# A change to a kernel

A Trainium2 kernel in Tile for eight cores. Each change is traced through the code before it is run; then its result is given, and at the end why.

## The reference

~~~python
import numpy as np
import jax
import jax.numpy as jnp
def _softmax(x, axis=-1):
    return jax.nn.softmax(x, axis=axis)
def _gelu(x):
    return jax.nn.gelu(x, approximate=True)
def _silu(x):
    return jax.nn.silu(x)
def _sigmoid(x):
    return jax.nn.sigmoid(x)
def _layernorm(x, axis=-1, eps=1e-05):
    m = jnp.mean(x, axis=axis, keepdims=True)
    v = jnp.var(x, axis=axis, keepdims=True)
    return (x - m) / jnp.sqrt(v + eps)
def _scatter_add(tgt, idx, src, axis=0):
    return tgt.at[idx].add(src)
def _segment_sum(src, seg, n):
    return jax.ops.segment_sum(src, seg, n)
kernel_name = 'mk_prb_d1_jaxref_r4_01d94d'
def setup_float32(seed: int=0):
    np.random.seed(seed)
    _w = jnp.asarray
    def _L0_attn_setup():
        import jax, jax.numpy as jnp
        import numpy as np
        B, N, E, H = (2, 512, 256, 8)
        HID = 256
        D = HID // H
        EPS = 1e-08
        def rms_norm(x, scale):
            rms = jnp.linalg.norm(x, axis=-1, keepdims=True) * x.shape[-1] ** (-0.5)
            return scale * (x / (rms + EPS))
        key = jax.random.key(0)
        ks = jax.random.split(key, 12)
        s = 0.02
        return {'x': jax.random.normal(ks[0], (B, N, E), jnp.float32), 'Wq': jax.random.normal(ks[1], (HID, E), jnp.float32) * s, 'bq': jnp.zeros((HID,), jnp.float32), 'Wk': jax.random.normal(ks[2], (HID, E), jnp.float32) * s, 'bk': jnp.zeros((HID,), jnp.float32), 'Wv': jax.random.normal(ks[3], (HID, E), jnp.float32) * s, 'bv': jnp.zeros((HID,), jnp.float32), 'Wu': jax.random.normal(ks[4], (HID, E), jnp.float32) * s, 'bu': jnp.zeros((HID,), jnp.float32), 'Wo': jax.random.normal(ks[5], (E, HID), jnp.float32) * s, 'bo': jnp.zeros((E,), jnp.float32), 'scale': jnp.ones((HID,), jnp.float32)}
    _L0_attn_in = _L0_attn_setup()
    def _L0_ffn_setup():
        import jax, jax.numpy as jnp
        import numpy as np
        B, T, D, E, H = (8, 512, 256, 8, 64)
        LN_EPS = 1e-05
        key = jax.random.key(0)
        ks = jax.random.split(key, 4)
        return {'x': jax.random.normal(ks[0], (B, T, D), dtype=jnp.float32), 'Wg': jax.random.normal(ks[1], (E, D), dtype=jnp.float32) * 0.02, 'ln_scale': jnp.ones((E, D), dtype=jnp.float32), 'ln_bias': jnp.zeros((E, D), dtype=jnp.float32), 'W1': jax.random.normal(ks[2], (E, D, H), dtype=jnp.float32) * 0.02, 'b1': jnp.zeros((E, H), dtype=jnp.float32), 'W2': jax.random.normal(ks[3], (E, H, D), dtype=jnp.float32) * 0.02, 'b2': jnp.zeros((E, D), dtype=jnp.float32)}
    _L0_ffn_in = _L0_ffn_setup()
    _d = {'L0_attn_x': _L0_attn_in['x'], 'L0_attn_Wq': _L0_attn_in['Wq'], 'L0_attn_bq': _L0_attn_in['bq'], 'L0_attn_Wk': _L0_attn_in['Wk'], 'L0_attn_bk': _L0_attn_in['bk'], 'L0_attn_Wv': _L0_attn_in['Wv'], 'L0_attn_bv': _L0_attn_in['bv'], 'L0_attn_Wu': _L0_attn_in['Wu'], 'L0_attn_bu': _L0_attn_in['bu'], 'L0_attn_Wo': _L0_attn_in['Wo'], 'L0_attn_bo': _L0_attn_in['bo'], 'L0_attn_scale': _L0_attn_in['scale'], 'L0_ffn_Wg': _L0_ffn_in['Wg'], 'L0_ffn_ln_scale': _L0_ffn_in['ln_scale'], 'L0_ffn_ln_bias': _L0_ffn_in['ln_bias'], 'L0_ffn_W1': _L0_ffn_in['W1'], 'L0_ffn_b1': _L0_ffn_in['b1'], 'L0_ffn_W2': _L0_ffn_in['W2'], 'L0_ffn_b2': _L0_ffn_in['b2']}
    _x0 = _d['L0_attn_x']
    _d['L0_attn_x'] = jax.random.normal(jax.random.fold_in(jax.random.key(0), 1), (2, 2048, 256), dtype=_x0.dtype)
    del _x0
    return _d
def reference_float32(L0_attn_x, L0_attn_Wq, L0_attn_bq, L0_attn_Wk, L0_attn_bk, L0_attn_Wv, L0_attn_bv, L0_attn_Wu, L0_attn_bu, L0_attn_Wo, L0_attn_bo, L0_attn_scale, L0_ffn_Wg, L0_ffn_ln_scale, L0_ffn_ln_bias, L0_ffn_W1, L0_ffn_b1, L0_ffn_W2, L0_ffn_b2):
    def _L0_attn_ref(x, Wq, bq, Wk, bk, Wv, bv, Wu, bu, Wo, bo, scale):
        import jax, jax.numpy as jnp
        import numpy as np
        B, N, E, H = (2, 512, 256, 8)
        HID = 256
        D = HID // H
        EPS = 1e-08
        def rms_norm(x, scale):
            rms = jnp.linalg.norm(x, axis=-1, keepdims=True) * x.shape[-1] ** (-0.5)
            return scale * (x / (rms + EPS))
        n = x.shape[-2]
        q = x @ Wq.T + bq
        u = x @ Wu.T + bu
        k = x @ Wk.T + bk
        v = x @ Wv.T + bv
        u = jax.nn.silu(u)
        v = jax.nn.silu(v)
        to_heads = lambda t: t.reshape(*t.shape[:-1], H, D).swapaxes(-3, -2)
        q, k, v = map(to_heads, (q, k, v))
        q = jax.nn.elu(q)
        k = jax.nn.elu(k)
        mask = jnp.tril(jnp.ones((n, n), q.dtype))
        energy = jnp.einsum('bhnd,bhmd->bhnm', q, k) * mask
        out = jnp.einsum('bhnm,bhmd->bhnd', energy, v)
        out = out.swapaxes(-3, -2).reshape(*x.shape[:-1], HID)
        out = rms_norm(out, scale)
        out = u * out
        return out @ Wo.T + bo
    def _L0_ffn_ref(x, Wg, ln_scale, ln_bias, W1, b1, W2, b2):
        import jax, jax.numpy as jnp
        import numpy as np
        B, T, D, E, H = (8, 512, 256, 8, 64)
        LN_EPS = 1e-05
        Bs, Ts, Ds = x.shape
        xt = x.reshape(Bs * Ts, Ds)
        logits = xt @ Wg.T
        top1 = jnp.argmax(logits, axis=-1)
        mu = jnp.mean(xt, axis=-1, keepdims=True)
        var = jnp.mean(jnp.square(xt - mu), axis=-1, keepdims=True)
        xhat = (xt - mu) * jax.lax.rsqrt(var + LN_EPS)
        n_experts = Wg.shape[0]
        def body(y, p):
            s_e, b_e, w1, bb1, w2, bb2, eid = p
            h = jax.nn.gelu((xhat * s_e + b_e) @ w1 + bb1, approximate=False)
            out = h @ w2 + bb2
            mask = (top1 == eid)[:, None].astype(out.dtype)
            return (y + mask * out, None)
        y0 = jnp.zeros_like(xt)
        y, _ = jax.lax.scan(body, y0, (ln_scale, ln_bias, W1, b1, W2, b2, jnp.arange(n_experts)))
        return y.reshape(Bs, Ts, Ds)
    x = L0_attn_x
    xn = _layernorm(x, axis=-1)
    x = x + _L0_attn_ref(xn, L0_attn_Wq, L0_attn_bq, L0_attn_Wk, L0_attn_bk, L0_attn_Wv, L0_attn_bv, L0_attn_Wu, L0_attn_bu, L0_attn_Wo, L0_attn_bo, L0_attn_scale) + _L0_ffn_ref(xn, L0_ffn_Wg, L0_ffn_ln_scale, L0_ffn_ln_bias, L0_ffn_W1, L0_ffn_b1, L0_ffn_W2, L0_ffn_b2)
    return x
_drawn_inputs = setup_float32
def setup_float32(seed=0):
    import zlib
    import numpy as np
    out = dict(_drawn_inputs(seed))
    spreads = {'L0_attn_bq': (0.0, 0.596),
     'L0_attn_bk': (0.0, 0.1),
     'L0_attn_bv': (0.0, 0.1),
     'L0_attn_bu': (0.0, 0.446),
     'L0_attn_bo': (0.0, 0.1),
     'L0_attn_scale': (1.0, 0.6),
     'L0_ffn_ln_scale': (1.0, 0.6),
     'L0_ffn_ln_bias': (0.0, 2.0),
     'L0_ffn_b1': (0.0, 0.8),
     'L0_ffn_b2': (0.0, 0.1)}
    factors = {}
    for name, (base, spread) in spreads.items():
        noise = np.random.default_rng([zlib.crc32(name.encode()), seed]).standard_normal(out[name].shape)
        drawn = base * np.exp(spread * noise) if base else spread * noise
        out[name] = jnp.asarray(drawn.astype(out[name].dtype))
    for name, factor in factors.items():
        out[name] = (out[name] * factor).astype(out[name].dtype)
    return out
def setup_inputs():
    return {k: jnp.asarray(v).astype(jnp.bfloat16) for k, v in setup_float32(0).items()}
def reference(**inputs):
    out = reference_float32(**{k: v.astype(jnp.float32) for k, v in inputs.items()})
    return jax.tree.map(lambda v: v.astype(jnp.bfloat16), out)
~~~

## The kernel

This version passes the check below. Lines that stand in the diff are not repeated here, as marked.

~~~python
import concourse.bass as bass
from concourse import mybir
from concourse.masks import make_identity
from concourse.replica_groups import get_cc_xor_peer_info
BF = mybir.dt.bfloat16
F32 = mybir.dt.float32
ENG = mybir.EngineType
ACT = mybir.ActivationFunctionType
OP = mybir.AluOpType
AX = mybir.AxisListType
PSUM = bass.MemoryType.PSUM
BIG = -1.0e30
def input_shard_spec():
    return {"L0_attn_x": ("core_a", ("core_b", "hbm"), None)}
def kernel(tc, ins, outs):
    nc = tc.nc
    out = outs[0]
# ... lines 18 to 91 stand in the diff
            xn = T("xn", [128, 4, 256])
            xT = T("xT", [128, 2, 512])
# ... lines 94 to 102 stand in the diff
                    for h in range(2):
                        nc.tensor.transpose(p[:, h, blk(a)], w[n][:, a, blk(h)], ident[:])
                return p
            def xtrans(src, pr):
                p = tpt([128, 2, 256])
                for i in range(2):
# ... lines 109 to 207 stand in the diff
                        p = get_cc_xor_peer_info(arm.logical, r ^ s)
                        cc.remote_dma(
# ... lines 210 to 225 stand in the diff
                            for j in range(4):
                                js = slice(32 * j, 32 * j + 32)
# ... lines 228 to 237 stand in the diff
                def attend(pr):
                    for i in range(2):
                        for g in range(2):
                            for j in range(4):
                                nc.tensor.matmul(
                                    po[pr][32 * j : 32 * j + 32, g, blk(i)],
# ... lines 244 to 278 stand in the diff
                for t in range(4):
                    nc.vector.scalar_tensor_tensor(lg[:, t], sw[:], mv[:, t, 0:1], pl[:, t], OP.mult, OP.add)
                mx = T("mx", [128, 4], F32)
                oh = T("oh", [128, 4, 8])
                bc = lambda a: a[:, :, None].to_broadcast([128, 4, 8])
                tie = T("tie", [128, 4, 8], F32)
                for e in range(8):
                    nc.gpsimd.memset(tie[:, :, e], float(8 - e))
                nc.vector.tensor_reduce(mx[:], lg[:], AX.X, OP.max)
                nc.vector.tensor_tensor(lg[:], lg[:], bc(mx), OP.is_equal)
# ... lines 289 to 362 stand in the diff
                def experts_out(pr):
                    p = mm([128, 2, 256])
                    for i in range(2):
                        t = 2 * pr + i
                        for m in range(4):
# ... lines 368 to 383 stand in the diff
                    for arm in tc.SwitchCoreId([ENG.Pool, ENG.SP], n=128):
                        r = arm.logical % 8
                        if r:
                            p = get_cc_xor_peer_info(arm.logical, r)
                            for t in ts:
                                cc.remote_dma(
                                    recv[:, t, r - 1, :], res[:, t], remote_sem=cc.sems[t],
                                    pid=p.peer_pid, routing_id=p.peer_routing_id, dma_engine_mask=p.peer_dma_mask,
                                )
                        else:
                            for t in ts:
                                cc.wait_inc(cc.sems[t], 3 * 16 + 4 * 8, acquire=[recv[:, t]])
                            for t in ts:
# ... lines 397 to 408 stand in the diff
~~~

## The check

Each version is built for the chip and then run in the instruction-level simulator with its race detector on. The run must end, and the outputs must be finite and agree with the reference within bounds. A version can fail by a data race, a semaphore race, a deadlock, NaN or inf, wrong values, a read of memory that it has not written, or a refusal by the build. The simulator fills memory that was never written with NaN and refuses most reads of bytes that still belong to an earlier tile. Tile gives a tile its slot at its first write; tiles of one tag take their slots in the order in which the code first writes them, while other ready work may be reordered; a deadlock over slots is found when the kernel is built.

## Change 1, to the kernel above

~~~diff
--- before.py
+++ after.py
@@ -18,74 +18,64 @@
     I = {k.replace("L0_", ""): v for k, v in ins.items()}
     with (
         tc.sbuf_pool(name="sb", bufs=1) as sb,
-        tc.tile_pool(name="tp", bufs=2, space=PSUM) as tp,
-        tc.tile_pool(name="mm", bufs=4, space=PSUM) as mmp,
+        nc.allow_low_precision(reason="sums of 3 or 4 terms, rounded once to bf16"),
+        tc.tile_pool(name="mm", bufs=6, space=PSUM) as mmp,
         tc.tile_pool(name="oo", bufs=1, space=PSUM) as oop,
     ):
         T = lambda name, shape, dt=BF: sb.tile(shape, dt, name=name)
         mm = lambda shape, dt=F32: mmp.tile(shape, dt, name="mm")
-        tpt = lambda shape, dt=BF: tp.tile(shape, dt, name="tp")
+        tpt = lambda shape: mm(shape, BF)
         blk = lambda i: slice(i * 128, (i + 1) * 128)
+        cols = lambda pr: slice(pr * 256, pr * 256 + 256)
+        pair = lambda pr: slice(2 * pr, 2 * pr + 2)
         xs = T("xs", [128, 4, 256])
         xv = I["attn_x"].rearrange("b (t p) d -> p (b t) d", p=128)
         nc.sync.dma_start(out=xs[:, 0:2], in_=xv[:, 0:2])
-        nc.scalar.dma_start(out=xs[:, 2:4], in_=xv[:, 2:4])
+        nc.sync.dma_start(out=xs[:, 2:4], in_=xv[:, 2:4])
         w = {}
-        for n, eng in (("Wk", nc.sync), ("Wv", nc.scalar), ("Wq", nc.sync), ("Wu", nc.sync), ("Wo", nc.sync)):
+        for n in ("Wk", "Wv", "Wq", "Wu"):
             w[n] = T("w_" + n, [128, 2, 256])
-            eng.dma_start(out=w[n][:], in_=I["attn_" + n].rearrange("(a p) e -> p a e", p=128))
+            nc.sync.dma_start(out=w[n][:], in_=I["attn_" + n].rearrange("(a p) e -> p a e", p=128))
         w1 = T("w1", [128, 2, 8, 64])
         for h in range(2):
             nc.sync.dma_start(out=w1[:, h], in_=I["ffn_W1"][:, blk(h), :].rearrange("e p c -> p e c"))
+        w["Wo"] = T("w_Wo", [128, 2, 256])
+        nc.sync.dma_start(out=w["Wo"][:], in_=I["attn_Wo"].rearrange("(a p) e -> p a e", p=128))
         w2 = T("w2", [128, 4, 256])
         nc.sync.dma_start(out=w2[:], in_=I["ffn_W2"].rearrange("e h d -> (e h) d").rearrange("(m p) d -> p m d", p=128))
         man = tc.manual_schedule(engines={ENG.PE, ENG.DVE, ENG.Activation, ENG.Pool})
-        col = tc.collective
-        sin = T("sin", [128, 3, 256])
+        sin = T("sin", [128, 3, 64])
         recv = T("recv", [128, 4, 7, 256])
         with man:
-            nc.gpsimd.memset(sin[:], 0.0)
             ones = T("ones", [128, 512])
             nc.vector.memset(ones[:], 1.0)
-            eps = T("eps", [128, 1], F32)
-            nc.vector.memset(eps[:], 1e-5)
-            half = T("half", [128, 4], F32)
+            half = T("half", [128, 2], F32)
             nc.vector.memset(half[:], 0.5)
+            nhalf = T("nhalf", [128, 4], F32)
+            nc.vector.memset(nhalf[:], -0.5)
+            bm = T("bm", [128, 256])
+            nc.vector.memset(bm[:], 0.0)
+            sm = T("sm", [128, 256])
+            nc.vector.memset(sm[:], 0.0)
+            b2 = T("b2", [128, 256])
+            nc.vector.memset(b2[:], 0.0)
+            nc.vector.memset(sin[:], 0.0)
+            ohT = T("ohT", [128, 512])
+            nc.vector.memset(ohT[:], 1.0)
+            mneg = T("mneg", [128, 8, 64])
+            nc.vector.memset(mneg[:], 0.0)
+            pre = T("pre", [128, 1], F32)
+            nc.scalar.activation(pre[:], ones[:, 0:1], ACT.Exp)
             ident = T("ident", [128, 128])
             make_identity(nc, ident[:])
-            sma = T("sma", [4, 256])
-            for row, n in enumerate(("attn_bk", "attn_bq", "attn_bu", "attn_scale")):
-                nc.gpsimd.dma_start(out=sma[row : row + 1, :], in_=I[n][None, :])
-            bv = T("bv", [1, 256])
-            nc.gpsimd.dma_start(out=bv[:], in_=I["attn_bv"][None, :])
-            smb = T("smb", [28, 256])
-            nc.gpsimd.dma_start(out=smb[0:8, :], in_=I["ffn_Wg"][:, :])
-            nc.gpsimd.dma_start(out=smb[8:16, :], in_=I["ffn_ln_scale"][:, :])
-            nc.gpsimd.dma_start(out=smb[16:24, :], in_=I["ffn_ln_bias"][:, :])
-            nc.gpsimd.dma_start(out=smb[24:28, 0:128], in_=I["ffn_b1"].rearrange("(m e) h -> m (e h)", m=4))
-            b2 = T("b2", [9, 256])
-            nc.gpsimd.dma_start(out=b2[0:8, :], in_=I["ffn_b2"][:, :])
-            nc.gpsimd.dma_start(out=b2[8:9, :], in_=I["attn_bo"][None, :])
-            bmask = T("bmask", [128, 128])
-            b4 = lambda a: a.rearrange("p (a b) -> p a b", b=32)
-            nc.gpsimd.affine_select(
-                out=b4(bmask[:]), in_=b4(ones[:, 0:128]),
-                pattern=[[-32, 4], [0, 32]], compare_op=OP.is_ge, fill=0.0, base=0, channel_multiplier=1,
-            )
-            nc.gpsimd.affine_select(
-                out=b4(bmask[:]), in_=b4(bmask[:]),
-                pattern=[[32, 4], [0, 32]], compare_op=OP.is_ge, fill=0.0, base=31, channel_multiplier=-1,
-            )
-            cmask = T("cmask", [128, 128])
-            def causal(dst, src, n):
-                nc.gpsimd.affine_select(
-                    out=dst, in_=src, pattern=[[0, n], [1, 128]] if n > 1 else [[1, 128]],
-                    compare_op=OP.is_ge, fill=0.0, base=0, channel_multiplier=-1,
-                )
-            causal(cmask[:], ones[:, 0:128], 1)
-            p = tpt([128, 512], F32)
-            for _ in range(5):
-                nc.tensor.matmul(p[:], lhsT=ones[:, 0:128], rhs=ones[:], start=True, stop=True)
+            for row, n in enumerate(("attn_bk", "attn_bq", "attn_bu", "attn_bv")):
+                nc.gpsimd.dma_start(out=bm[row : row + 1, :], in_=I[n][None, :])
+            po = [oop.tile([128, 2, 256], F32, name=f"o{pr}") for pr in range(2)]
+            def warm(k, n=512):
+                for _ in range(k):
+                    nc.tensor.matmul(
+                        po[1][:].rearrange("p a b -> p (a b)")[:, 0:n], lhsT=ones[:, 0:128], rhs=ones[:, 0:n], start=True, stop=True
+                    )
             st = T("st", [128, 4, 6], F32)
             mv = T("mv", [128, 4, 2], F32)
             rstd = T("rstd", [128, 4], F32)
@@ -94,9 +84,6 @@
             xnT = T("xnT", [128, 2, 512])
             xhT = T("xhT", [128, 2, 512])
             wT = {n: T("wT_" + n, [128, 2, 256]) for n in ("Wk", "Wv", "Wq", "Wu", "Wo")}
-            def stats(t):
-                nc.vector.bn_stats(out=st[:, t], in_=xs[:, t])
-                nc.vector.bn_aggr(out=mv[:, t], in_=st[:, t])
             def wtrans(n):
                 p = tpt([128, 2, 256])
                 for a in range(2):
@@ -109,99 +96,137 @@
                     for h in range(2):
                         nc.tensor.transpose(p[:, h, blk(i)], src[:, 2 * pr + i, blk(h)], ident[:])
                 return p
-            half_cols = lambda pr: slice(pr * 256, pr * 256 + 256)
-            pair = lambda pr: slice(2 * pr, 2 * pr + 2)
-            for t in range(4):
-                stats(t)
-                if t % 2:
-                    pr = t // 2
-                    nc.scalar.activation(rstd[:, pair(pr)], mv[:, pair(pr), 1], ACT.Sqrt, bias=eps[:])
-                    p = xtrans(xs, pr)
-                    nc.scalar.copy(xT[:, :, half_cols(pr)], p[:])
-            for pr in range(2):
-                nc.vector.reciprocal(rstd[:, pair(pr)], rstd[:, pair(pr)])
-                for t in range(2 * pr, 2 * pr + 2):
+            def stats(pr):
+                for t in (2 * pr, 2 * pr + 1):
+                    nc.vector.bn_stats(out=st[:, t], in_=xs[:, t])
+                for t in (2 * pr, 2 * pr + 1):
+                    nc.vector.bn_aggr(out=mv[:, t], in_=st[:, t])
+                nc.gpsimd.tensor_scalar(rstd[:, pair(pr)], mv[:, pair(pr), 1], 1e-5, None, OP.add)
+                nc.gpsimd.tensor_tensor(rstd[:, pair(pr)], rstd[:, pair(pr)], nhalf[:, 0:2], OP.pow)
+            def normal(pr):
+                for t in (2 * pr, 2 * pr + 1):
                     nc.vector.tensor_scalar(xn[:, t], xs[:, t], mv[:, t, 0:1], rstd[:, t : t + 1], OP.subtract, OP.mult)
+            warm(4)
+            px = [xtrans(xs, 0)]
+            warm(1)
+            px.append(xtrans(xs, 1))
+            warm(1)
+            stats(0)
+            stats(1)
+            pk_ = wtrans("Wk")
+            nc.scalar.copy(xT[:, :, cols(0)], px[0][:])
+            nc.scalar.copy(wT["Wk"][:], pk_[:])
+            pv_ = wtrans("Wv")
+            warm(1)
+            normal(0)
+            p0 = xtrans(xn, 0)
+            nc.scalar.copy(wT["Wv"][:], pv_[:])
+            nc.scalar.copy(xnT[:, :, cols(0)], p0[:])
+            pq_ = wtrans("Wq")
+            warm(1)
+            normal(1)
+            p1 = xtrans(xn, 1)
+            nc.vector.tensor_copy(xnT[:, :, cols(1)], p1[:])
+            nc.scalar.copy(wT["Wq"][:], pq_[:])
+            for row, n, k in ((0, "attn_scale", 1), (8, "ffn_Wg", 8), (16, "ffn_ln_scale", 8), (24, "ffn_ln_bias", 8)):
+                nc.gpsimd.dma_start(out=sm[row : row + k, :], in_=I[n][None, :] if k == 1 else I[n][:, :])
+            nc.gpsimd.dma_start(out=sm[32:36, 0:128], in_=I["ffn_b1"].rearrange("(m e) h -> m (e h)", m=4))
+            nc.gpsimd.dma_start(out=b2[0:8, :], in_=I["ffn_b2"][:, :])
+            nc.gpsimd.dma_start(out=b2[8:9, :], in_=I["attn_bo"][None, :])
+            cmask = T("cmask", [128, 128])
+            def causal(dst, src, n):
+                nc.gpsimd.affine_select(
+                    out=dst, in_=src, pattern=[[0, n], [1, 128]] if n > 1 else [[1, 128]],
+                    compare_op=OP.is_ge, fill=0.0, base=0, channel_multiplier=-1,
+                )
+            causal(cmask[:], ones[:, 0:128], 1)
             rstd2 = T("rstd2", [128, 4], F32)
             nmr2 = T("nmr2", [128, 4], F32)
             nc.gpsimd.tensor_tensor(rstd2[:], rstd[:], rstd[:], OP.mult)
             nc.gpsimd.tensor_tensor(rstd2[:], rstd2[:], mv[:, :, 1], OP.mult)
-            pk_ = wtrans("Wk")
-            nc.scalar.copy(wT["Wk"][:], pk_[:])
-            pv_ = wtrans("Wv")
-            nc.scalar.copy(wT["Wv"][:], pv_[:])
-            nc.scalar.activation(rstd2[:], rstd2[:], ACT.Sqrt, bias=eps[:])
-            for pr in range(2):
-                p = xtrans(xn, pr)
-                nc.vector.tensor_copy(xnT[:, :, half_cols(pr)], p[:])
-            smT = T("smT", [128, 2, 4], F32)
-            p = tpt([128, 2, 4])
-            for h in range(2):
-                nc.tensor.transpose(p[:, h], sma[:, blk(h)], ident[0:4, 0:4])
-            nc.vector.tensor_copy(smT[:], p[:])
-            bk_, bq_, bu_, sc_ = ([smT[:, g, c : c + 1] for g in range(2)] for c in range(4))
-            pq_ = wtrans("Wq")
-            nc.scalar.copy(wT["Wq"][:], pq_[:])
+            nc.gpsimd.tensor_scalar(rstd2[:], rstd2[:], 1e-5, None, OP.add)
+            nc.gpsimd.tensor_tensor(rstd2[:], rstd2[:], nhalf[:], OP.pow)
+            nc.gpsimd.tensor_tensor(rstd2[:], rstd2[:], rstd[:], OP.mult)
+            xh = T("xh", [128, 4, 256])
+            for t in range(4):
+                nc.gpsimd.tensor_scalar(xh[:, t], xs[:, t], mv[:, t, 0:1], rstd2[:, t : t + 1], OP.subtract, OP.mult)
+            nc.gpsimd.affine_select(
+                out=mneg[0:8], in_=mneg[0:8], pattern=[[1, 8], [0, 64]], compare_op=OP.is_equal, fill=BIG, base=0,
+                channel_multiplier=-1,
+            )
             kT = T("kT", [128, 2, 512])
             qT = T("qT", [128, 2, 512])
-            def project(n, g):
-                p = mm([128, 512])
-                for h in range(2):
-                    nc.tensor.matmul(p[:], lhsT=wT[n][:, h, blk(g)], rhs=xnT[:, h], start=h == 0, stop=h == 1)
+            uT = T("uT", [128, 2, 512])
+            v = T("v", [128, 4, 256])
+            kk = T("kk", [128, 4, 256])
+            def project(n, pr, row):
+                p = mm([128, 2, 256])
+                for g in range(2):
+                    nc.tensor.matmul(p[:, g], lhsT=bm[:, blk(g)], rhs=ident[:, row : row + 1].to_broadcast([128, 256]), start=True, stop=False)
+                    for h in range(2):
+                        nc.tensor.matmul(p[:, g], lhsT=wT[n][:, h, blk(g)], rhs=xnT[:, h, cols(pr)], start=False, stop=h == 1)
                 return p
-            def elu1(n, bias, g, eng):
-                p = project(n, g)
-                e = sb.tile([128, 512], F32, name=f"elu_{n}{g}")
-                nc.scalar.activation(e[:], p[:], ACT.Exp, bias=bias[g])
-                eng.tensor_scalar(e[:], e[:], 1.0, -1.0, OP.min, OP.add)
-                return p, e
-            def elu2(pe, bias, dst, g):
-                nc.vector.scalar_tensor_tensor(dst[:, g], pe[0][:], bias[g], pe[1][:], OP.add, OP.max)
-            v = T("v", [128, 4, 256])
-            th = T("th", [128, 4, 256])
-            kk = T("kk", [128, 4, 256])
+            def eexp(p, name):
+                e = sb.tile([128, 2, 256], F32, name=name)
+                nc.scalar.activation(e[:], p[:], ACT.Exp)
+                return e
+            def elu(p, e, dst, pr):
+                nc.vector.tensor_scalar(e[:], e[:], 1.0, -1.0, OP.min, OP.add)
+                nc.vector.tensor_tensor(dst[:, :, cols(pr)], e[:], p[:], OP.max)
             def vproj(pr):
                 p = mm([128, 2, 256])
                 for i in range(2):
-                    for h in range(2):
-                        nc.tensor.matmul(p[:, i], lhsT=xnT[:, h, blk(2 * pr + i)], rhs=wT["Wv"][:, h], start=h == 0, stop=False)
-                    nc.tensor.matmul(p[:, i], lhsT=ones[0:1, 0:128], rhs=bv[:], start=False, stop=True)
-                nc.scalar.activation(th[:, pair(pr)], p[:], ACT.Tanh, scale=0.5)
+                    nc.tensor.matmul(p[:, i], lhsT=ident[:, 3:4].to_broadcast([128, 128]), rhs=bm[:], start=True, stop=False)
+                    for h in range(2):
+                        nc.tensor.matmul(p[:, i], lhsT=xnT[:, h, blk(2 * pr + i)], rhs=wT["Wv"][:, h], start=False, stop=h == 1)
                 return p
-            def silu2(p, pr):
-                nc.vector.scalar_tensor_tensor(v[:, pair(pr)], th[:, pair(pr)], 1.0, p[:], OP.add, OP.mult)
+            def tanh(p, name):
+                th = T(name, [128, 2, 256])
+                nc.scalar.activation(th[:], p[:], ACT.Tanh, scale=0.5)
+                return th
+            def silu2(dst, p, th):
+                nc.vector.scalar_tensor_tensor(dst, th[:], 1.0, p[:], OP.add, OP.mult)
             def ktrans(pr):
                 p = tpt([128, 2, 256])
                 for i in range(2):
                     for g in range(2):
                         nc.tensor.transpose(p[:, i, blk(g)], kT[:, g, blk(2 * pr + i)], ident[:])
                 nc.scalar.copy(kk[:, pair(pr)], p[:])
-            for g in range(2):
-                elu2(elu1("Wk", bk_, g, nc.vector), bk_, kT, g)
-            pv = [vproj(pr) for pr in range(2)]
-            for pr in range(2):
-                silu2(pv[pr], pr)
+            pk0 = project("Wk", 0, 0)
+            ek0 = eexp(pk0, "ek0")
+            pk1 = project("Wk", 1, 0)
+            ek1 = eexp(pk1, "ek1")
+            elu(pk0, ek0, kT, 0)
+            pv0 = vproj(0)
+            tv0 = tanh(pv0, "tv0")
+            elu(pk1, ek1, kT, 1)
+            pv1 = vproj(1)
+            tv1 = tanh(pv1, "tv1")
+            silu2(v[:, pair(0)], pv0, tv0)
+            pq0 = project("Wq", 0, 1)
+            ktrans(0)
+            eq0 = eexp(pq0, "eq0")
+            silu2(v[:, pair(1)], pv1, tv1)
+            pq1 = project("Wq", 1, 1)
+            ktrans(1)
+            eq1 = eexp(pq1, "eq1")
             pu_ = wtrans("Wu")
-            qe = [elu1("Wq", bq_, g, nc.gpsimd) for g in range(2)]
-            for pr in range(2):
-                ktrans(pr)
-            S = T("S", [128, 256])
-            L = T("L", [128, 4, 256])
-            def state(n, po):
-                for g in range(2):
-                    for t in range(n):
-                        nc.tensor.matmul(po[:, blk(g)], lhsT=kk[:, t, blk(g)], rhs=v[:, t, blk(g)], start=t == 0, stop=t == n - 1)
-            def mask_state(dst, po, n):
-                nc.vector.tensor_tensor(
-                    dst.rearrange("p (n c) -> p n c", n=n), po.rearrange("p (n c) -> p n c", n=n),
-                    bmask[:, None, :].to_broadcast([128, n, 128]), OP.mult,
-                )
-            with col(replica_groups=[list(range(8))], shared_outs=[sin[:], recv[:]], sems=5) as cc:
-                pS = mm([128, 256])
-                state(4, pS[:])
-                mask_state(S[:], pS[:], 2)
-                for g in range(2):
-                    elu2(qe[g], bq_, qT, g)
+            nc.scalar.copy(wT["Wu"][:], pu_[:])
+            nc.scalar.copy(xT[:, :, cols(1)], px[1][:])
+            elu(pq0, eq0, qT, 0)
+            S = T("S", [128, 64])
+            P = T("P", [128, 3, 2, 32])
+            with tc.collective(replica_groups=[list(range(8))], shared_outs=[sin[:], recv[:]], sems=5) as cc:
+                ps = mm([128, 4, 2, 32])
+                for t in range(4):
+                    for g in range(2):
+                        for j in range(4):
+                            c = slice(g * 128 + 32 * j, g * 128 + 32 * j + 32)
+                            nc.tensor.matmul(
+                                ps[32 * j : 32 * j + 32, t, g], lhsT=kk[:, t, c], rhs=v[:, t, c],
+                                start=t == 0 and g == 0, stop=t == 3 and g == 1,
+                            )
+                nc.vector.tensor_reduce(S[:], ps[:].rearrange("p t g c -> p (g c) t"), AX.X, OP.add)
                 for arm in tc.SwitchCoreId([ENG.Pool], n=128):
                     r = arm.logical % 8
                     for s in range(r + 1, (r // 4) * 4 + 4):
@@ -210,16 +235,10 @@
                             sin[:, r % 4, :], S[:], remote_sem=cc.sems[4],
                             pid=p.peer_pid, routing_id=p.peer_routing_id, dma_engine_mask=p.peer_dma_mask,
                         )
-                    if r % 4:
-                        cc.wait_inc(cc.sems[4], 16 * (r % 4), acquire=[sin[:]])
-                nc.scalar.copy(wT["Wu"][:], pu_[:])
-                pL = mm([128, 2, 256])
-                for n in (1, 2):
-                    state(n, pL[:, n - 1])
-                mask_state(L[:, 1:3].rearrange("p n c -> p (n c)"), pL[:].rearrange("p n c -> p (n c)"), 4)
+                nc.vector.tensor_copy(P[:], ps[:, 0:3])
+                elu(pq1, eq1, qT, 1)
                 em = T("em", [128, 2, 4, 4, 128])
-                po = [oop.tile([128, 2, 256], F32, name=f"o{pr}") for pr in range(2)]
-                def energies(pr):
+                def energies(pr, nact):
                     ps = [mm([128, 2, 2, 128]) for _ in range(4)]
                     for i in range(2):
                         for g in range(2):
@@ -228,10 +247,10 @@
                                 ts = blk(2 * pr + i)
                                 nc.tensor.matmul(ps[j][:, i, g], lhsT=kT[js, g, ts], rhs=qT[js, g, ts], start=True, stop=True)
                     f = lambda j: ps[j][:].rearrange("p i g n -> p (i g) n")
-                    for j in (2, 3):
+                    for j in range(4 - nact, 4):
                         nc.scalar.copy(em[:, pr, j], f(j))
                         causal(em[:, pr, j], em[:, pr, j], 4)
-                    for j in (0, 1):
+                    for j in range(4 - nact):
                         nc.vector.tensor_tensor(
                             em[:, pr, j], f(j), cmask[:, None, :].to_broadcast([128, 4, 128]), OP.mult
                         )
@@ -244,35 +263,38 @@
                                     lhsT=v[:, 2 * pr + i, g * 128 + 32 * j : g * 128 + 32 * j + 32],
                                     rhs=em[:, pr, j, 2 * i + g], start=i == 0 and g == 0, stop=False,
                                 )
-                    for i in range(2):
-                        t = 2 * pr + i
-                        if t:
-                            for g in range(2):
-                                nc.tensor.matmul(
-                                    po[pr][:, g, blk(i)], lhsT=L[:, t, blk(g)], rhs=qT[:, g, blk(t)], start=False, stop=False
-                                )
-                energies(0)
-                pL3 = mm([128, 256])
-                state(3, pL3[:])
-                mask_state(L[:, 3], pL3[:], 2)
-                uT = T("uT", [128, 2, 512])
-                for g in range(2):
-                    p = project("Wu", g)
-                    nc.scalar.activation(uT[:, g], p[:], ACT.Silu, bias=bu_[g])
-                smbT = T("smbT", [128, 2, 24])
+                def states(pr, st, n0, stop):
+                    for g in range(2):
+                        for j in range(4):
+                            js = slice(32 * j, 32 * j + 32)
+                            nc.tensor.matmul(
+                                po[pr][js, g, 128 * n0 : 256], lhsT=st(js, g), rhs=qT[js, g, pr * 256 + 128 * n0 : pr * 256 + 256],
+                                start=False, stop=stop and g == 1,
+                            )
+                local = lambda t: (lambda js, g: P[js, t, g])
+                pu0 = project("Wu", 0, 2)
+                tu0 = tanh(pu0, "tu0")
+                energies(0, 2)
+                smT = T("smT", [128, 2, 36])
+                scl = T("scl", [128, 2], F32)
                 b1T = T("b1T", [128, 4], F32)
-                p = tpt([128, 2, 28])
+                pm = tpt([128, 2, 128])
                 for h in range(2):
-                    r = 28 if h == 0 else 24
-                    nc.tensor.transpose(p[:, h, 0:r], smb[0:r, blk(h)], ident[0:r, 0:r])
-                nc.vector.tensor_copy(smbT[:], p[:, :, 0:24])
-                nc.vector.tensor_copy(b1T[:], p[:, 0, 24:28])
+                    nc.tensor.transpose(pm[:, h], sm[:, blk(h)], ident[:])
+                nc.vector.tensor_copy(smT[:], pm[:, :, 0:36])
+                nc.vector.tensor_copy(b1T[:], pm[:, 0, 32:36])
+                nc.vector.tensor_copy(scl[:], pm[:, :, 0])
+                silu2(uT[:, :, cols(0)], pu0, tu0)
                 pl = mm([128, 5, 8])
                 for h in range(2):
-                    nc.tensor.matmul(pl[:, 4], lhsT=ones[:, 0:128], rhs=smbT[:, h, 0:8], start=h == 0, stop=h == 1)
+                    nc.tensor.matmul(pl[:, 4], lhsT=ones[:, 0:128], rhs=smT[:, h, 8:16], start=h == 0, stop=h == 1)
                 for t in range(4):
                     for h in range(2):
-                        nc.tensor.matmul(pl[:, t], lhsT=xT[:, h, blk(t)], rhs=smbT[:, h, 0:8], start=h == 0, stop=h == 1)
+                        nc.tensor.matmul(pl[:, t], lhsT=xT[:, h, blk(t)], rhs=smT[:, h, 8:16], start=h == 0, stop=h == 1)
+                attend(0)
+                states(0, local(0), 1, False)
+                pu1 = project("Wu", 1, 2)
+                tu1 = tanh(pu1, "tu1")
                 sw = T("sw", [128, 8], F32)
                 nc.vector.tensor_scalar(sw[:], pl[:, 4], -1.0, None, OP.mult)
                 lg = T("lg", [128, 4, 8], F32)
@@ -289,74 +311,64 @@
                 nc.vector.tensor_tensor(lg[:], lg[:], tie[:], OP.mult)
                 nc.vector.tensor_reduce(mx[:], lg[:], AX.X, OP.max)
                 nc.vector.tensor_tensor(oh[:], lg[:], bc(mx), OP.is_equal)
-                attend(0)
-                energies(1)
-                ohT = T("ohT", [9, 512])
-                nc.gpsimd.memset(ohT[:], 1.0)
-                mneg = T("mneg", [8, 8, 64])
-                nc.gpsimd.memset(mneg[:], 0.0)
-                nc.gpsimd.affine_select(
-                    out=mneg[:], in_=mneg[:], pattern=[[1, 8], [0, 64]], compare_op=OP.is_equal, fill=BIG, base=0,
-                    channel_multiplier=-1,
-                )
-                nc.vector.reciprocal(rstd2[:], rstd2[:])
-                nc.vector.tensor_tensor(rstd2[:], rstd2[:], rstd[:], OP.mult)
-                nc.vector.scalar_tensor_tensor(nmr2[:], mv[:, :, 0], -1.0, rstd2[:], OP.mult, OP.mult)
-                xh = T("xh", [128, 4, 256])
+                energies(1, 2)
+                silu2(uT[:, :, cols(1)], pu1, tu1)
                 w1s = T("w1s", [128, 2, 8, 64])
-                for t in range(4):
-                    nc.gpsimd.tensor_scalar(xh[:, t], xs[:, t], rstd2[:, t : t + 1], nmr2[:, t : t + 1], OP.mult, OP.add)
                 for h in range(2):
-                    nc.gpsimd.tensor_tensor(w1s[:, h], w1[:, h], smbT[:, h, 8:16, None].to_broadcast([128, 8, 64]), OP.mult)
+                    nc.gpsimd.tensor_tensor(w1s[:, h], w1[:, h], smT[:, h, 16:24, None].to_broadcast([128, 8, 64]), OP.mult)
                 for pr in range(2):
                     p = xtrans(xh, pr)
-                    nc.scalar.copy(xhT[:, :, half_cols(pr)], p[:])
-                attend(1)
+                    nc.scalar.copy(xhT[:, :, cols(pr)], p[:])
                 p = tpt([8, 512])
                 for t in range(4):
                     nc.tensor.transpose(p[:, blk(t)], oh[:, t], ident[:])
                 nc.vector.tensor_copy(ohT[0:8], p[:])
+                attend(1)
+                states(1, local(0), 0, False)
+                states(1, local(1), 0, False)
+                states(1, local(2), 1, False)
                 pb = mm([128, 4])
                 for e in range(8):
                     for h in range(2):
                         nc.tensor.matmul(
                             pb[64 * (e % 2) : 64 * (e % 2) + 64, e // 2 : e // 2 + 1],
-                            lhsT=w1[:, h, e], rhs=smbT[:, h, 16 + e : 17 + e], start=h == 0, stop=h == 1,
+                            lhsT=w1[:, h, e], rhs=smT[:, h, 24 + e : 25 + e], start=h == 0, stop=h == 1,
                         )
                 b1e = T("b1e", [128, 4], F32)
                 nc.vector.tensor_tensor(b1e[:], pb[:], b1T[:], OP.add)
-                pw = wtrans("Wo")
-                for g in range(2):
-                    nc.vector.tensor_scalar(wT["Wo"][:, g], pw[:, g], sc_[g], None, OP.mult)
-                sp = T("sp", [128, 256])
-                nc.vector.tensor_tensor(sp[:], sin[:, 0], sin[:, 1], OP.add)
-                nc.vector.tensor_tensor(sp[:], sp[:], sin[:, 2], OP.add)
                 hT = T("hT", [128, 4, 512])
                 for m in range(4):
                     p = mm([128, 512])
                     for h in range(2):
                         nc.tensor.matmul(p[:], lhsT=w1s[:, h, 2 * m : 2 * m + 2], rhs=xhT[:, h], start=h == 0, stop=False)
-                    nc.tensor.matmul(p[:], lhsT=mneg[:, 2 * m : 2 * m + 2], rhs=ohT[0:8], start=False, stop=True)
+                    nc.tensor.matmul(p[:], lhsT=mneg[:, 2 * m : 2 * m + 2], rhs=ohT[:], start=False, stop=True)
                     nc.scalar.activation(hT[:, m], p[:], ACT.Gelu, bias=b1e[:, m : m + 1])
+                pw = wtrans("Wo")
+                for g in range(2):
+                    nc.vector.tensor_scalar(wT["Wo"][:, g], pw[:, g], scl[:, g : g + 1], 0.5, OP.mult, OP.mult)
+                for arm in tc.SwitchCoreId([ENG.Pool], n=128):
+                    r = arm.logical % 8
+                    if r % 4:
+                        cc.wait_inc(cc.sems[4], 16 * (r % 4), acquire=[sin[:]])
+                sp = T("sp", [128, 2, 32])
+                nc.vector.tensor_reduce(sp[:].rearrange("p g c -> p (g c)"), sin[:].rearrange("p r c -> p c r"), AX.X, OP.add)
                 sq = T("sq", [128, 2, 2, 256])
                 uo = T("uo", [128, 2, 2, 256])
                 rr = [T(f"rr{pr}", [128, 2], F32) for pr in range(2)]
-                rs = T("rs", [128, 4, 256], F32)
                 res = T("res", [128, 4, 256])
+                mean = T("mean", [128, 1])
+                nc.gpsimd.memset(mean[:], 1.0 / 256.0)
                 def earlier(pr):
-                    for g in range(2):
-                        nc.tensor.matmul(
-                            po[pr][:, g], lhsT=sp[:, blk(g)], rhs=qT[:, g, half_cols(pr)], start=False, stop=g == 1
-                        )
+                    states(pr, lambda js, g: sp[js, g], 0, True)
                     nc.scalar.activation(sq[:, pr], po[pr][:], ACT.Square)
-                    nc.vector.tensor_tensor(uo[:, pr], po[pr][:], uT[:, :, half_cols(pr)], OP.mult)
+                    nc.vector.tensor_tensor(uo[:, pr], po[pr][:], uT[:, :, cols(pr)], OP.mult)
                 def rms(pr):
                     p = mm([128, 2])
                     for i in range(2):
                         for g in range(2):
-                            nc.tensor.matmul(p[:, i : i + 1], lhsT=sq[:, pr, g, blk(i)], rhs=ones[:, 0:1], start=g == 0, stop=g == 1)
+                            nc.tensor.matmul(p[:, i : i + 1], lhsT=sq[:, pr, g, blk(i)], rhs=mean[:], start=g == 0, stop=g == 1)
                     r = rr[pr]
-                    nc.vector.tensor_scalar(r[:], p[:], 1.0 / 256.0, None, OP.mult)
+                    nc.vector.tensor_copy(r[:], p[:])
                     nc.gpsimd.tensor_tensor(r[:], r[:], half[:, 0:2], OP.pow)
                     nc.vector.tensor_scalar(r[:], r[:], 2e-8, None, OP.add)
                     nc.vector.reciprocal(r[:], r[:])
@@ -368,16 +380,18 @@
                             nc.tensor.matmul(p[:, i], lhsT=hT[:, m, blk(t)], rhs=w2[:, m], start=m == 0, stop=False)
                         nc.tensor.matmul(p[:, i], lhsT=ohT[:, blk(t)], rhs=b2[:], start=False, stop=False)
                         nc.tensor.matmul(p[:, i], lhsT=ident[:], rhs=xs[:, t], start=False, stop=True)
-                    nc.scalar.copy(rs[:, pair(pr)], p[:])
-                def final(pr):
+                    return p
+                def final(pr, rs):
                     p = mm([128, 2, 256])
+                    y = T(f"y{pr}", [128, 2, 256], F32)
                     for i in range(2):
                         t = 2 * pr + i
                         for g in range(2):
                             nc.tensor.matmul(p[:, i], lhsT=uo[:, pr, g, blk(i)], rhs=wT["Wo"][:, g], start=g == 0, stop=g == 1)
                     for i in range(2):
                         t = 2 * pr + i
-                        nc.vector.scalar_tensor_tensor(res[:, t], p[:, i], rr[pr][:, i : i + 1], rs[:, t], OP.mult, OP.add)
+                        nc.scalar.mul(y[:, i], p[:, i], rr[pr][:, i : i + 1])
+                        nc.vector.tensor_tensor(res[:, t], rs[:, i], y[:, i], OP.add)
                 o = out.rearrange("b (c t p) d -> p t (b c) d", p=128, t=4)
                 def gather(pr):
                     ts = range(2 * pr, 2 * pr + 2)
@@ -397,12 +411,12 @@
                                 nc.sync.dma_start(out=o[:, t, 0, :], in_=res[:, t])
                                 nc.sync.dma_start(out=o[:, t, 1:8, :], in_=recv[:, t])
                 earlier(0)
+                earlier(1)
                 rms(0)
-                earlier(1)
+                rs0 = experts_out(0)
+                final(0, rs0)
+                gather(0)
                 rms(1)
-                experts_out(0)
-                final(0)
-                gather(0)
-                experts_out(1)
-                final(1)
+                rs1 = experts_out(1)
+                final(1, rs1)
                 gather(1)
~~~

### Trace

1. Hunks, in order.
 - Pools: `tp` goes, `mm` has 6 buffers, `oo` keeps `o0` and `o1`. `tpt` becomes `mm(shape, BF)`. A low-precision permission is added.
 - Loads: all go to `nc.sync`; `sin` becomes [128,3,64].
 - Constants: `nhalf`, zero-padded `bm`, `sm`, `b2`, `mneg`, and `ohT` of ones. `bmask`, `eps`, `sma`, `smb` go.
 - Prologue: `warm` on `po[1]`; `rstd` by Pool `pow`; `xh` built early on Pool.
 - Projections: biases enter by matmul; ELU per column pair; v and u by tanh.
 - State: `ps` [128,4,2,32], `S` [128,64], `P` [128,3,2,32]. `L` and `mask_state` go.
 - Collective: sends stay, `wait_inc` moves to a second `SwitchCoreId`.
 - Tail: `sp` by reduce, `mean`, `rs` left in PSUM, `scalar.mul` in `final`.

2. PSUM space: 6 + 2 = 8 banks of 2 KiB. The largest `mm` tile is [128,2,256] fp32 = 2048 bytes, and the bf16 ones are 1024. It fits exactly.

3. Do the six slots deadlock? First writes: `px0`, `px1`, `pk_`, `pv_`, `p0`, `pq_` fill them.
 - `p1` needs one back: `px0` is freed by the ACT copy into `xT`, which comes before every other PSUM copy there.
 - `pk0`, `pk1`, `pv0`, `pv1` take the slots of `pk_`, `pv_`, `p0`, `pq_`, whose ACT copies all precede `ek0`. `pq0` takes that of `p1`, freed by DVE. `px1` stays held.
 - `ktrans(0)` needs a seventh: `elu(pk0...)` on DVE frees `pk0`, and needs only `ek0`, earlier on ACT. `pq1` takes the slot of `pk1`. `ktrans(1)` takes that of `pv0`, freed by `silu2` after `tv0`. `pu_` takes that of `pv1`.
 - `ps` uses the slot freed by the first `ktrans` copy.
 Slots are taken from a free pool, so long-lived `px1` blocks nobody. Closed up to `ps`.

4. Later slots. At `energies(0, 2)` the holders can be `pu0`, `ps`, `pq1`, with four new tiles, seven in all. DVE reaches the reduce, the `P` copy and `elu(pq1...)` before it needs any energy tile, and they depend on earlier PE and ACT work, so `ps` and `pq1` go free. `pm` waits for one energy tile, released by ACT or DVE. At `energies(1, 2)` the holders are `pl`, `pu1` and four tiles, six; the `lg` reads also precede them on DVE. At the tail `rs0`, the `final` tile and one `rms` tile suffice. No cycle.

5. Bias matmuls. `lhsT=bm[:, blk(g)]` with `rhs=ident[:, row : row + 1].to_broadcast([128, 256])` gives out[m,n] = bm[row,m]. Rows are bk 0, bq 1, bu 2, bv 3; the calls use 0, 1, 2, and `vproj` uses `ident[:, 3:4]` as the stationary operand, giving bm[3,n]. Rows 4 to 127 are zeroed by `nc.vector.memset(bm[:], 0.0)`, so no NaN enters K=128. The `start=True` of g=1 clears bits in the bank after g=0 has finished; the Trainium skill, "PSUM — Partial Sum Buffer", says bits are cleared and data is not. Closed.

6. ELU: e = min(exp(x),1) − 1, then max(e,x), with x now including the bias. For x=−1 that is max(−0.632,−1) = −0.632; for x=2 it is 2. The second tensor is PSUM and the first SBUF, so there is one PSUM input. Correct.

7. Norms. `rstd` = (var+1e-5)^−0.5 on Pool, with SBUF operands only. `rstd2` = (rstd²·var+1e-5)^−0.5·rstd, and `xh` = (xs−mean)·rstd2. Writers precede readers in dataflow. `nmr2` is declared but neither written nor read, so it brings no read of stale bytes.

8. State matmuls. For j, `ps[32 * j : 32 * j + 32, t, g]`: t=0,g=0 starts and clears quadrant j. Each of the remaining seven (t,g) pairs lands on separate columns whose bits are clear, so it overwrites; t=3,g=1 stops. The middle trip t=2,g=0 writes columns 128 to 159. Every element is written exactly once in all four quadrants. The reduce over t reads 64×4 and writes `S` bf16, covered by `allow_low_precision`.

9. `states`. First trip: pr=0, P[js,0,g] is [32 dk, 32 dv], q columns 128:256, output `po[0][js, g, 128:256]`. For pr=1: local 0 and 1 to both blocks, local 2 to the second. Tile t thus receives exactly states 0..t−1. `earlier` adds `sp` to all and stops at g=1 for each j.

10. Does `states` collide in PSUM? Row tile 32j writes into shared bank `po[pr]`. The Trainium skill's PSUM page quotes a warning that different row tiles must not access one bank at once, while its measured collision is on one bank × quadrant. Here row tile j writes only quadrant j, and different quadrants of one bank ran clean for engine pairs. The preceding `attend` uses all 128 rows of column group j, hence shares sub-arrays with the later row tile j. Under the measured rule this closes; under the wider quoted sentence some doubt stays.

11. Start bits there: `warm` leaves bits set in `po[1]`, but `attend` has `start=i == 0 and g == 0` for each j, clearing every quadrant first. `po[0]` likewise. Closed.

12. Exchange. Core 1 sends to 2 and 3 into slot 1; core 3 sends nothing and waits 48; core 0 waits for nothing. `cc.wait_inc(cc.sems[4], 16 * (r % 4), ...)` now follows unrelated Pool work but all sends precede it in every core, so no mutual wait forms. `sp` is emitted after it with `acquire=[sin[:]]`. Unused `sin` slots are zero from the DVE memset before the collective opens. Some arms are now empty (r=3 and 7 in the first switch, 0 and 4 in the second); the diff shows no reason for a refusal.

13. Padded operands. `sm` is zeroed, with rows 0, 8–15, 16–23, 24–31 and 32–35 loaded; after transposing, readers use 8:16, 16:24, `24 + e` and 32:36, and `scl` uses column 0. They match. `pm` needs 2·128·2 = 512 bytes. `ohT` rows 8–127 are one; `b2` row 8 is bo and 9–127 zero; `mneg` rows 8–127 are zero. Extra K rows add zero.

14. Scale. v and u are both doubled. Normalisation by 2·rms+2e-8 removes v's factor; the 0.5 in `wT["Wo"]` removes u's. `mean` is 1/256, exact in bf16, so `rms` matches the old product.

15. `final`: `nc.scalar.mul(y[:, i], p[:, i], rr[pr][:, i : i + 1])` takes a per-partition pointer, which ACTIVATE's scale allows; whether the wrapper takes it is the small build risk. DVE then adds PSUM `rs` and SBUF `y`, one PSUM input. `rs` and `p` are different banks.

16. ACT `Square` and DVE `uo` both read `po[pr]`; Tile serialises two engines on one bank. Removed names (`eps`, `L`, `bmask`, `half_cols`) have no printed reader left.

17. Weighing: nothing fails on a printed line. The riskiest new access is the row-tiled write in `states` into one shared bank; it closes because `po[pr][js, ...]` and `P[js, ...]` use the same `js`, so row tiles never meet in a quadrant. Lesser doubts are the empty arms and the pointer in `scalar.mul`. The forecast is a pass.

Verdict before the run: it passes the check (chance of passing: 77 in 100).

### Result

The version passed the check.

## Why change 1 passed

A near version gave wrong values:

~~~text
AssertionError: relative error 1.143064e-01 > 2e-2
assert 0.11430639918641036 < 0.02
~~~

From that version to this one:

~~~diff
--- before.py
+++ after.py
@@ -152,5 +152,5 @@
                 nc.gpsimd.tensor_scalar(xh[:, t], xs[:, t], mv[:, t, 0:1], rstd2[:, t : t + 1], OP.subtract, OP.mult)
             nc.gpsimd.affine_select(
-                out=mneg[:], in_=mneg[:], pattern=[[1, 8], [0, 64]], compare_op=OP.is_equal, fill=BIG, base=0,
+                out=mneg[0:8], in_=mneg[0:8], pattern=[[1, 8], [0, 64]], compare_op=OP.is_equal, fill=BIG, base=0,
                 channel_multiplier=-1,
             )
~~~

The place that broke in the near version was the padding of the expert mask. The earlier kernel held `mneg` in 8 partitions and multiplied it with `ohT[0:8]`. This change makes `mneg` and `ohT` 128 partitions high and contracts all of them in `lhsT=mneg[:, 2 * m : 2 * m + 2], rhs=ohT[:]`. `nc.vector.memset(ohT[:], 1.0)` leaves ones in rows 8 to 127, so the same rows of `mneg` must be zero.

`nc.vector.memset(mneg[:], 0.0)` makes them zero, and the select keeps them so by touching only `mneg[0:8]`. It compares e − p with 0 and fills `BIG` where they differ. In rows 0 to 7 that leaves zero on the diagonal.

In the near version the select covered `mneg[:]`. For p from 8 to 127, e − p is never 0, so all 120 rows became −1e30. Each expert's pre-activation then gained about −1.2e32, for the chosen expert too, and Gelu likely gave zero everywhere. That is finite, which fits `relative error 1.143064e-01 > 2e-2` rather than NaN. The slice is the only difference between the two runs. The rule comes from the code: padded contraction rows add nothing only if one operand is zero there.

The trace in hindsight. The forecast was right. Step 13 decided this point: "`mneg` rows 8–127 are zero" is true. It did not quote the `mneg[0:8]` select that keeps them so, and step 17 ranked `states` as riskiest instead.

Step 2 is false in "the bf16 ones are 1024": `pm`, `tpt([128, 2, 128])`, takes 512 bytes, as step 13 itself counts. The bank total is unaffected. Step 1 is too broad in "Loads: all go to `nc.sync`": the rows of `bm`, `sm` and `b2` are still loaded with `nc.gpsimd.dma_start`. Step 4 is false in "`pm` waits for one energy tile": once `ps` and `pq1` are free, `pu0` and the four energy tiles hold five of the six slots, so `pm` can take the sixth and the first tile that has to wait is `pl`. The absence of a cycle is unaffected.

The pass settles the builder's doubts in steps 12 and 15, the empty arms and the pointer operand of `nc.scalar.mul`. It also settles that the simulator accepts the row-tiled writes of step 10; the chip is not run.

To carry over. When a small matmul operand is padded to 128 partitions, check every later write to the padding: here an `affine_select` over the whole tile would have filled rows that the other operand multiplies by one.
